# A change to a kernel

A Trainium2 kernel in raw Bass. Each change is traced through the code before it is run; then its result is given, and at the end why.

## The inputs

The reference program's inputs, by name, type and shape:

~~~text
x: float32 [4, 512, 128]
ctx_1024: float32 [4, 77, 128]
mask_BxS2_bf0: bool [4, 77]
L0_attn_Wq: float32 [128, 128]
L0_attn_bq: float32 [128]
L0_attn_Wk: float32 [128, 128]
L0_attn_bk: float32 [128]
L0_attn_Wv: float32 [128, 128]
L0_attn_bv: float32 [128]
L0_attn_Wo: float32 [128, 128]
L0_attn_bo: float32 [128]
L0_xattn_Q_W: float32 [128, 128]
L0_xattn_K_W: float32 [128, 128]
L0_xattn_V_W: float32 [128, 128]
L0_ffn_wqkv: float32 [2, 128, 1536]
L0_ffn_q_scale: float32 [2, 64]
L0_ffn_k_scale: float32 [2, 64]
L0_ffn_wo: float32 [2, 512, 128]
L0_ffn_ln_g: float32 [2, 128]
L0_ffn_ln_b: float32 [2, 128]
L0_ffn_w1: float32 [2, 128, 682]
L0_ffn_b1: float32 [2, 682]
L0_ffn_w2: float32 [2, 341, 128]
L0_ffn_b2: float32 [2, 128]
L1_attn_Wq: float32 [16, 8, 8]
L1_attn_Wk: float32 [16, 8, 8]
L1_attn_Wv: float32 [16, 8, 8]
L1_attn_W_O: float32 [128, 128]
L1_xattn_Wk: float32 [128, 128]
L1_xattn_Wv: float32 [128, 128]
L1_xattn_bv: float32 [128]
L1_xattn_Wq: float32 [128, 128]
L1_xattn_bq: float32 [128]
L1_xattn_Wo: float32 [128, 128]
L1_xattn_bo: float32 [128]
L1_ffn_gate_W: float32 [128, 8]
L1_ffn_gate_b: float32 [8]
L1_ffn_W1: float32 [8, 128, 256]
L1_ffn_b1: float32 [8, 256]
L1_ffn_W2: float32 [8, 256, 128]
L1_ffn_b2: float32 [8, 128]
L1_ffn_ln_gamma: float32 [128]
L1_ffn_ln_beta: float32 [128]
L2_attn_Wq: float32 [128, 128]
L2_attn_Wk: float32 [128, 128]
L2_attn_Wv: float32 [128, 128]
L2_attn_Wo: float32 [128, 128]
L2_attn_bo: float32 [128]
L2_attn_wk_comp: float32 [16]
L2_attn_wv_comp: float32 [16]
L2_attn_pe: float32 [16, 128]
L2_attn_Wg: float32 [128, 3]
L2_attn_bg: float32 [3]
L2_xattn_W: float32 [128, 128]
L2_xattn_b: float32 [128]
L2_xattn_D: float32 [1, 128]
L2_ffn_w_gate: float32 [128, 8]
L2_ffn_w_noise: float32 [128, 8]
L2_ffn_Wd: float32 [8, 128, 64]
L2_ffn_bd: float32 [8, 64]
L2_ffn_Wu: float32 [8, 64, 128]
L2_ffn_bu: float32 [8, 128]
L3_attn_ln_w: float32 [128]
L3_attn_ln_b: float32 [128]
L3_attn_in_proj_w: float32 [128, 512]
L3_attn_in_proj_b: float32 [512]
L3_attn_conv_w: float32 [256, 4]
L3_attn_conv_b: float32 [256]
L3_attn_x_proj_w: float32 [256, 96]
L3_attn_dt_proj_w: float32 [64, 256]
L3_attn_dt_proj_b: float32 [256]
L3_attn_A_log: float32 [256, 16]
L3_attn_D: float32 [256]
L3_attn_out_proj_w: float32 [256, 128]
L3_attn_out_proj_b: float32 [128]
L3_xattn_in_proj_weight: float32 [384, 128]
L3_xattn_in_proj_bias: float32 [384]
L3_xattn_out_proj_weight: float32 [128, 128]
L3_xattn_out_proj_bias: float32 [128]
L3_xattn_lambda_q1: float32 [4]
L3_xattn_lambda_k1: float32 [4]
L3_xattn_lambda_q2: float32 [4]
L3_xattn_lambda_k2: float32 [4]
L3_ffn_w_gate: float32 [512, 128]
L3_ffn_w_up: float32 [512, 128]
L3_ffn_w_down: float32 [128, 512]
~~~

## The kernel

This version passes the check below. Parts that the changes do not touch are left out, as marked.

~~~python
from collections import Counter
import numpy as np
import concourse.bass as bass
from concourse import mybir
F32 = mybir.dt.float32
BF16 = mybir.dt.bfloat16
U32 = mybir.dt.uint32
U8 = mybir.dt.uint8
ALU = mybir.AluOpType
ACT = mybir.ActivationFunctionType
AX = mybir.AxisListType
P = 128
B = 4
T = 512
D = 128
NT = T // P
S2 = 77
NEG = -1.0e30
FAR = -(2.0 ** 100)
# ... lines 20 to 40 left out
def rotary_tables():
    half = np.arange(0, F0_HD, 2, dtype=np.float32)
# ... lines 43 to 55 left out
def rope_tables():
# ... lines 57 to 60 left out
    pair = (f % A2_HD) // 2
    c, s = np.cos(a)[:, pair].T, np.sin(a)[:, pair].T
    return c, s * np.where(f % 2 == 0, -1.0, 1.0)[:, None]
def halfwords(a):
    bits = np.ascontiguousarray(a, np.float32).view(np.uint32) >> 16
    return np.ascontiguousarray(bits[:, 0::2] | (bits[:, 1::2] << 16)).view(np.float32)
def constants():
# ... lines 68 to 98 left out
    c["a2_seen"] = np.where(np.concatenate(seen, 1), 0.0, NEG)
    c["query_id"] = q[:, None] + 32 * np.arange(A2_J)[None, :]
    i, j = (p % 32)[:, None], np.arange(4)[None, :]
    c["submap"] = np.where(i < 16, i // 4 == j, i == 16 + j)
    c = {k: np.ascontiguousarray(v, np.float32) for k, v in c.items()}
    j, q = np.arange(F0_WIN)[None, :], (p % F0_WIN)[:, None]
    own, before = j <= q, j >= q
# ... lines 106 to 112 stand in the diff
def blockdiag(w):
    out = np.zeros((D, D), w.dtype)
    for h in range(w.shape[0]):
        out[8 * h:8 * h + 8, 8 * h:8 * h + 8] = w[h]
    return out
def term_places():
    out = np.zeros((4, 32, 2, 2, 3, P), np.float32)
    for pair in range(2):
# ... lines 121 to 152 left out
def segments(a):
    c = constants()
    seg = {}
# ... lines 156 to 164 left out
    seg["l0_xattn"] = [("x0_wq", a["L0_xattn_Q_W"].T), ("x0_wk", a["L0_xattn_K_W"].T), ("x0_wv", a["L0_xattn_V_W"].T)]
# ... lines 166 to 172 left out
               (f"f0_w1{l}", a["L0_ffn_w1"][l]),
               (f"f0_b1a{l}", column(a["L0_ffn_b1"][l][:F0_HID])), (f"f0_b1g{l}", column(a["L0_ffn_b1"][l][F0_HID:])),
               (f"f0_w2{l}", chunks(a["L0_ffn_w2"][l])), (f"f0_b2{l}", rows(a["L0_ffn_b2"][l]))]
# ... lines 176 to 182 stand in the diff
    seg["l1_xattn"] = [("x1_wq", a["L1_xattn_Wq"].T), ("x1_wk", a["L1_xattn_Wk"].T), ("x1_wv", a["L1_xattn_Wv"].T),
                       ("x1_wo", a["L1_xattn_Wo"].T), ("x1_bq", column(a["L1_xattn_bq"])),
                       ("x1_bv", rows(a["L1_xattn_bv"])), ("x1_bo", rows(a["L1_xattn_bo"]))]
    b2 = np.zeros((2, 2 * M1_E, D), np.float32)
    for i in range(2):
        b2[i, i * M1_E:(i + 1) * M1_E] = a["L1_ffn_b2"]
    seg["l1_ffn"] = [("m1_wg", a["L1_ffn_gate_W"]), ("m1_bg", rows(a["L1_ffn_gate_b"])),
# ... lines 190 to 194 left out
    seg["l2_attn"] = [(k, c[k]) for k in ("rope_c", "rope_s", "query_id", "fourfold", "quadmask", "a2_seen")] + [
# ... lines 196 to 226 left out
def pack(a):
    where, pieces, parts, at = {}, {}, [], 0
# ... lines 229 to 250 left out
    def link(self, ins):
        self.step(ins)
        self.wait()
class Lane:
    def __init__(self, net, index):
        nc = net.nc
        self.net, self.index = net, index
# ... lines 258 to 267 left out
        self.normed = [nc.alloc_semaphore(f"lane{index}_{k}") for k in ("statistics", "variance", "deviation", "normed", "turned", "features")]
        self.area = net.take(SCRATCH)
        self.tiles = {}
        self.pool = [nc.alloc_semaphore(f"lane{index}_signal{i}") for i in range(SIGNALS)]
        self.count = [0] * SIGNALS
        self.done = nc.alloc_semaphore(f"lane{index}_done")
        self.finished = 0
        self.steps = [nc.alloc_semaphore(f"lane{index}_{e}_step") for e in ("scalar", "pool", "vector")]
# ... lines 276 to 279 left out
    def bank(self, i, lo=0, hi=512):
        return self.psum[:, 512 * i + lo:512 * i + hi]
    def finish(self, ins):
        ins.then_inc(self.done, 1)
class Signals:
    def __init__(self, lane):
        self.lane, self.names, self.start = lane, {}, list(lane.count)
    def index(self, name):
        if name not in self.names:
            self.names[name] = len(self.names)
        return self.names[name]
    def up(self, name):
        i = self.index(name)
        self.lane.count[i] += 1
        return self.lane.pool[i], 1
    def at(self, name, n):
        i = self.index(name)
        return self.lane.pool[i], self.start[i] + n
# ... lines 298 to 305 left out
        self.lane, self.stage, self.at = lane, stage, 0
# ... lines 307 to 315 left out
class Net:
    def __init__(self, nc, where, pieces):
        self.nc, self.where, self.next = nc, where, SBUF_LOW
# ... lines 319 to 330 left out
        self.spot, at = {}, 0
# ... lines 332 to 337 left out
        self.early = nc.alloc_sbuf_tensor_at("early", [P, pieces["prepare"][1] - pieces["prepare"][0]], F32,
                                             offset=self.lanes[1].area)
# ... lines 340 to 342 left out
        at, self.next = self.next, self.next + -(-size // 32) * 32
        assert self.next <= SBUF_HIGH
        return at
    def sb(self, name, shape, dt=F32):
        at = self.take(int(np.prod(shape[1:])) * {F32: 4, BF16: 2, U8: 1}[dt])
        return self.nc.alloc_sbuf_tensor_at(name, shape, dt, offset=at)
    def w(self, key, lo=0, hi=None):
        seg, at, n, r = self.where[key]
        lo, hi = at + lo, at + (n if hi is None else hi)
        if seg == "base":
            return self.base[0:r, lo:hi]
        if seg == "prepare":
            return self.early[0:r, lo:hi]
        return self.ring[0:r, self.spot[seg][0] + lo:self.spot[seg][0] + hi]
    def w16(self, key):
        return self.w(key).bitcast(BF16)
    def entry(self, ln, name, seg):
        waits = []
        for k in ("base", "rows", seg, *(["contexts"] if seg not in ("l0_attn", "prepare") else [])):
            if k in self.loaded and (ln.index, name, k) not in self.met:
                self.met.add((ln.index, name, k))
                waits.append((self.loaded[k], 48 if k == "contexts" else 16))
        if ln.index == 0 and seg[:2] == "l3" and (name, "tables") not in self.met:
            self.met.add((name, "tables"))
            waits.append((self.lanes[1].done, 1))
        return waits
class Entry:
# ... lines 370 to 372 left out
    def early(self, eng):
# ... lines 374 to 382 left out
def tile(t, n=P):
    return slice(t * n, (t + 1) * n)
def bc(ap, n):
    return ap.unsqueeze(1).to_broadcast([ap.shape[0], n, ap.shape[1]])
def bci(ap, n):
    return ap.unsqueeze(2).to_broadcast([ap.shape[0], ap.shape[1], n])
def by_tile(ap):
    return ap.rearrange("p (t d) -> p t d", t=NT)
# ... lines 391 to 396 left out
        last = v.bn_aggr(ln.mv[:, t, :], ln.bn[:, t, :])
# ... lines 398 to 403 left out
def norm_apply(ln, s, v, src, dst, tag=""):
# ... lines 405 to 407 left out
    for t in range(NT):
        v.tensor_scalar(dst[:, t, :], src[:, t, :], ln.mv[:, t, 0:1], ln.rstd[:, t:t + 1],
                        ALU.subtract, ALU.mult).then_inc(*s.up(tag + "norm_ready"))
def norm_tensor(ln, s, pe, bank, src, tag=""):
# ... lines 412 to 414 left out
        last = pe.transpose(bank[:, tile(t)], src[:, t, :], ln.net.w("ident"))
    last.then_inc(*s.up(tag + "normT_in_psum"))
class Norm:
    def __init__(self, net, ln, k, j, row):
        self.ln, self.k, self.j, self.x, self.xn = ln, k, j, net.x[:, row, :, :], ln.rows[k % 2]
        self.now, self.to_come = [], []
        self.statistics, self.variance, self.deviation, self.normed, self.turned, self.features = ln.normed
    def wait(self, eng, n=NT):
# ... lines 423 to 429 left out
    def tensor(self, pe, bank, norms):
        for m in norms:
            if m.j is not None:
                for t in range(NT):
                    yield
                    m.wait(pe, t + 1)
                    last = pe.transpose(bank[:, tile(t)], m.xn[:, t, :], m.ln.net.w("ident"))
                last.then_inc(m.turned, 1)
    def scalar(self, act, bank, norms):
        for m in norms:
            if m.j is not None:
                yield
                act.wait_ge(m.turned, m.j + 1)
                act.activation(m.ln.xnT[:, :], bank, ACT.Copy).then_inc(m.features, 1)
# ... lines 444 to 453 left out
    def apply(self, v, norms):
        for m in norms:
            ln = m.ln
            yield
            v.wait_ge(m.variance, m.k + 1)
            v.wait_ge(m.deviation, m.k + 1)
            for t in range(NT):
                v.tensor_scalar(m.xn[:, t, :], m.x[:, t, :], ln.next_mv[:, t, 0:1], ln.next_rstd[:, t:t + 1],
                                ALU.subtract, ALU.mult).then_inc(m.normed, 1)
# ... lines 463 to 473 left out
def l0_attn(net, ln, row, s, sb, enter):
    w, ps, x = net.w, ln.bank, net.x[:, row, :, :]
    norm = ln.norm
    G = 4
# ... lines 478 to 493 left out
    mx = sb("mx", [P, G])
# ... lines 495 to 500 left out
    scale = A0_HD ** -0.5
    score_bank, turn_bank = (1, 2), (0, 3)
    def tensor(pe):
# ... lines 504 to 538 left out
        for g in range(G + 1):
            if g < G:
# ... lines 541 to 543 left out
                pe.matmul(ps(score_bank[g % 2]), qsel[:, tile(g)], kT[:, :], start=True, stop=True)\
                  .then_inc(*s.up("scores_in_psum"))
# ... lines 546 to 552 left out
                    last = pe.transpose(ps(turn_bank[j % 2])[:, tile(t)], a[:, j, tile(t)], w("ident"))
# ... lines 554 to 603 left out
        st = ln.vec_steps
# ... lines 605 to 661 left out
def cross_attn(net, ln, row, s, sb, enter, wq, wk, wv=None, bq=None, bv=None, wo=None, bo=None, scale=1.0, relu=False, kd=None,
               masked=False):
    w, ps, x = net.w, ln.bank, net.x[:, row, :, :]
    norm = ln.norm
# ... lines 666 to 671 left out
    mx = sb("mx", [P, NT])
# ... lines 673 to 685 left out
        pe.matmul(ps(1, 0, S2), w(wk), ctxT, start=True, stop=True).then_inc(*s.up("k_in_psum"))
# ... lines 687 to 704 left out
            last = pe.transpose(ps(2)[0:S2, tile(t)], a[:, t, :], w("ident"))
# ... lines 706 to 748 left out
    def vector(v):
        enter(v)
        st = ln.vec_steps
# ... lines 752 to 765 left out
        if masked:
            v.wait_ge(*s.at("scores_in_psum", 1))
# ... lines 768 to 770 left out
        else:
            v.wait_ge(*s.at("scores_in_psum", 1))
            st.link(v.tensor_reduce(mx[:, :], scores, AX.X, ALU.max))
        v.tensor_scalar(nmx[:, :], mx[:, :], -scale, None, ALU.mult).then_inc(*s.up("max_ready"))
# ... lines 775 to 787 left out
def f0_attn(net, ln, row, s, sb, enter, l):
    w, ps, x = net.w, ln.bank, net.x[:, row, :, :]
    norm = ln.norm
    y = norm.xn
    HB, W = F0_HB, T // F0_WIN
# ... lines 793 to 795 left out
    va = sb("va", [P, NT, F0_IN])
    vb = sb("vb", [P, NT, F0_IN])
    mx = sb("mx", [P, W, HB])
# ... lines 799 to 809 left out
    half = (slice(0, 64), slice(64, P))
# ... lines 811 to 817 left out
    def tensor(pe):
# ... lines 819 to 822 left out
                last = pe.transpose(ps(0)[:, tile(t)], y[:, t, :], w("ident"))
# ... lines 824 to 830 left out
        def values(t):
# ... lines 832 to 852 left out
        def scores(c):
# ... lines 854 to 859 left out
            bank = ps(c % 2).rearrange("p (b k) -> p b k", b=HB)
            pe.matmul(bank, net.w16("ident16"), bc(band[:, 1 + c % 2 if c else 0, :], HB), start=True, stop=False)
            for hb in range(HB):
                for e in range(2):
                    apart = T // 2 if c % 2 else T // 2 - F0_WIN
                    first = hb * T + F0_WIN * t
                    if c:
                        keys = kT[half[e], first:first + 2 * apart].rearrange("p (h k) -> p h k", h=2)[:, :, 0:F0_WIN]
                        to = bank[half[e], hb, :].rearrange("p (h k) -> p h k", h=2)
                    else:
                        keys, to = kT[half[e], first:first + F0_WIN], bank[half[e], hb, 0:F0_WIN]
                    last = pe.matmul(to, qT[half[e], hb, block(c)], keys, start=False, stop=(hb == HB - 1))
            last.then_inc(*s.up("scores_in_psum"))
        def turn(c):
            yield
            pe.wait_ge(*s.at("probs_ready", c + 1))
            if c >= 1:
                pe.wait_ge(*s.at("aT_ready", c))
            for hb in range(HB):
                last = pe.transpose(ps(2)[:, tile(hb)], a[:, c % 3, hb, :], w("ident"))
            last.then_inc(*s.up("aT_in_psum"))
        def apply(c):
            t = c // 2
            yield
            pe.wait_ge(*s.at("aT_ready", c + 1))
            if c == 0:
                pe.wait_ge(*s.landed("vb_ready", 2))
            if c % 2 == 0 and t >= 1:
                pe.wait_ge(*s.at("oT_ready", t))
            for hb in range(HB):
                for e in range(2):
                    f = slice((2 * hb + e) * F0_HD, (2 * hb + e + 1) * F0_HD)
                    last = pe.matmul(ps(3)[half[e], P * hb + 64 * (c % 2):P * hb + 64 * (c % 2) + 64], (va if c % 2 else vb)[:, t, f],
                                     aT[:, c % 2, hb, half[e]], start=True, stop=True)
            last.then_inc(*s.up("blocks_done"))
# ... lines 895 to 908 left out
    def scalar(act):
# ... lines 910 to 925 left out
        def inverse(k):
            yield
            act.wait_ge(*s.at("log_ready", HB * (k + 1)))
            act.activation(rn[:, HB * k:HB * (k + 1), :], rn[:, HB * k:HB * (k + 1), :], ACT.Exp, scale=-0.5).then_inc(*s.up("rn_ready"))
# ... lines 930 to 941 left out
        for t in range(NT):
            yield
            act.wait_ge(*s.at("va_in_psum", t + 1))
            act.activation(va[:, t, :], ps(t % 2), ACT.Copy).then_inc(*s.up("va_ready"))
        for i in range(W + 3):
# ... lines 947 to 959 left out
            if i < W:
                act.wait_ge(*s.at("shifted", i + 1))
                act.activation(a[:, i % 3, :, :], a[:, i % 3, :, :], ACT.Exp, scale=8.0).then_inc(*s.up("exp_ready"))
# ... lines 963 to 976 left out
    def vector(v_):
        enter(v_)
        st = ln.vec_steps
# ... lines 980 to 982 left out
        def scale(n):
# ... lines 984 to 1006 left out
        for i in range(W + 1):
# ... lines 1008 to 1013 left out
            if i < W:
                bank = ps(i % 2).rearrange("p (b k) -> p b k", b=HB)
                yield
                v_.wait_ge(*s.at("scores_in_psum", i + 1))
# ... lines 1018 to 1021 left out
                v_.tensor_tensor(a[:, i % 3, :, :], bank, bci(mx[:, i, :], P), ALU.subtract).then_inc(*s.up("shifted"))
# ... lines 1023 to 1025 left out
    def sync(sp):
# ... lines 1027 to 1037 left out
        sp.dma_start(vb[0:64, :, :], va[0:64, :, :]).then_inc(*s.lands("vb_ready"))
        sp.dma_start(vb[64:P, 1:NT, :], va[64:P, 0:NT - 1, :]).then_inc(*s.lands("vb_ready"))
    return tensor, scalar, gpsimd, vector, sync
def f0_mlp(net, ln, row, s, sb, enter, l):
    w, ps, x = net.w, ln.bank, net.x[:, row, :, :]
    norm = ln.norm
# ... lines 1044 to 1056 left out
        yield from norm_tensor(ln, s, pe, ps(1), src=hn)
# ... lines 1058 to 1080 left out
    def scalar(act):
        enter(act)
        act.activation(h[:, :, 0:64], y[:, :, 0:64], ACT.Copy).then_inc(*s.up("shifted_ready"))
        yield
        act.wait_ge(*s.at("shift_in_psum", 1))
        act.activation(h[:, :, 64:D], ps(0, 0, NT * 64).rearrange("p (t d) -> p t d", t=NT), ACT.Copy)\
           .then_inc(*s.up("shifted_ready"))
        yield
        act.wait_ge(*s.at("normT_in_psum", 1))
        act.activation(hT[:, :], ps(1), ACT.Identity, bias=w(f"f0_b{l}"), scale=w(f"f0_g{l}")).then_inc(*s.up("hT_ready"))
        for c, (_, n) in enumerate(F0_CH):
            yield
            act.wait_ge(*s.at("gate_in_psum", c + 1))
            act.activation(gate[0:n, c, :], ps(gate_bank[c])[0:n, :], ACT.Gelu, bias=w(f"f0_b1g{l}", c, c + 1)[0:n, :])\
               .then_inc(*s.up("gate_ready"))
        yield from norm.scalar(act, ps(1), norm.to_come)
# ... lines 1097 to 1100 left out
    def vector(v):
        enter(v)
        st = ln.vec_steps
# ... lines 1104 to 1118 left out
        if l < F0_L - 1:
            ln.finish(v.tensor_tensor(y[:, :, :], y[:, :, :], by_tile(ps(0)), ALU.add))
        else:
            st.link(v.tensor_tensor(y[:, :, :], y[:, :, :], by_tile(ps(0)), ALU.add))
            ln.finish(v.tensor_tensor(x, x, y[:, :, :], ALU.add))
    return tensor, scalar, gpsimd, vector
def l1_attn(net, ln, row, s, sb, enter):
# ... lines 1126 to 1132 stand in the diff
    part = {"q": sb("q_parts", [P, 3, T], BF16), "k": sb("k_parts", [P, 3, T], BF16)}
    rest = sb("rest", [P, 2, T])
# ... lines 1135 to 1149 stand in the diff
        enter.early(pe)
        norm.wait_features(pe)
        pe.matmul(ps(1), w("a1_wq"), ln.xnT[:, :], start=True, stop=True).then_inc(*s.up("qk_in_psum"))
# ... lines 1153 to 1161 left out
        for n in range(4):
# ... lines 1163 to 1166 left out
            for i in range(3):
                for j in range(SETS):
                    last = pe.matmul(ps(j), places[group[j], n // 2, n % 2, i, :], part["qk"[n % 2]][group[j], i, :],
                                     start=(i == 0), stop=(i == 2))
            last.then_inc(*s.up("placed_in_psum"))
# ... lines 1172 to 1229 stand in the diff
            last = pe.matmul(ps(0)[:, tile(t)], cat[:, 32 * t:32 * t + 32, :].rearrange("p e c -> p (e c)"),
                             w("a1_wo"), start=True, stop=True)
        last.then_inc(*s.up("y_in_psum"))
    def scalar(act):
        enter(act)
        for i, name in enumerate("qk"):
            yield
            act.wait_ge(*s.at("qk_in_psum", i + 1))
            act.activation(part[name][:, 0, :], ps(1 + i), ACT.Copy).then_inc(*s.up("first_parts"))
        yield
        act.wait_ge(*s.at("v_in_psum", 1))
        act.wait_ge(*s.at("va_filled", 1))
        act.activation(va[:, :, :, 0:A1_HD], ps(3).rearrange("p (t h d) -> p t h d", t=NT, h=A1_H), ACT.Copy)\
           .then_inc(*s.up("va_ready"))
        for i, name in enumerate("qk"):
            yield
            act.wait_ge(*s.at("rest_ready", i + 1))
            act.activation(part[name][:, 1, :], rest[:, i, :], ACT.Copy).then_inc(*s.up("second_parts"))
        for n in range(4):
            yield
# ... lines 1250 to 1278 stand in the diff
            g.tensor_tensor(part[name][:, 2, :], rest[:, i, :], part[name][:, 1, :], ALU.subtract).then_inc(*s.up("third_parts"))
        yield from norm.gpsimd(g)
    def vector(v):
        enter(v)
        st = ln.vec_steps
        for i, name in enumerate("qk"):
            yield
            v.wait_ge(*s.at("first_parts", i + 1))
            v.scalar_tensor_tensor(out=rest[:, i, :], in0=part[name][:, 0, :], scalar=-1.0, in1=ps(1 + i), op0=ALU.mult, op1=ALU.add)\
             .then_inc(*s.up("rest_ready"))
        for n in range(4):
            yield
            v.wait_ge(*s.at("placed_in_psum", n + 1))
            to = ops[:, SETS + n // 2:2 * SETS:2, n % 2, :]
            if n % 2:
                ins = v.tensor_scalar(to, banks(2, 2), w("a1_lift", n // 2, n // 2 + 1), None, ALU.add)
            else:
                ins = v.tensor_copy(to, banks(2, 2))
            ins.then_inc(*s.up("high_placed"))
# ... lines 1298 to 1332 stand in the diff
        ln.finish(v.tensor_tensor(x, x, by_tile(ps(0)), ALU.add))
    return tensor, scalar, gpsimd, vector
def top2(net, v, st, values, sel, top, topi, topf):
    for t in range(NT):
        st.step(v.max(top[:, t, :], values[:, t, :]))
    st.wait()
    for t in range(NT):
        st.step(v.max_index(topi[:, t, :], top[:, t, :], values[:, t, :]))
# ... lines 1341 to 1343 left out
        last = v.tensor_tensor(sel[:, :, i, :], net.w("iota8").rearrange("p (t e) -> p t e", t=NT), bci(topf[:, :, i], 8), ALU.is_equal)
        st.step(last)
    st.wait()
def l1_ffn(net, ln, row, s, sb, enter):
    w, ps, x = net.w, ln.bank, net.x[:, row, :, :]
    norm = ln.norm
# ... lines 1350 to 1353 left out
    mx = sb("mx", [P, NT])
# ... lines 1355 to 1383 left out
                    last = pe.transpose(ps(3)[:, tile(t)], boost[:, t, :], w("ident"))
# ... lines 1385 to 1401 left out
                        last = pe.transpose(ps(3)[0:2 * E, tile(t)], sel[:, t, :, :].rearrange("p i e -> p (i e)"), w("ident"))
# ... lines 1403 to 1424 left out
    def scalar(act):
        enter(act)
        for i in range(2):
# ... lines 1428 to 1431 left out
            for e in range(E + 1):
# ... lines 1433 to 1442 left out
                if n == 1 and i == 0:
                    act.wait_ge(*s.at("logits_shifted", 1))
                    act.activation(gate[:, :, :], lg[:, :, :], ACT.Exp).then_inc(*s.up("gate_exp"))
# ... lines 1446 to 1453 left out
        yield from norm_pool(ln, s, g, tag="out_")
    def vector(v):
        enter(v)
        st = ln.vec_steps
        def logits():
# ... lines 1459 to 1462 left out
            v.tensor_tensor(lg[:, :, :], lg[:, :, :], bci(mx[:, :], E), ALU.subtract).then_inc(*s.up("logits_shifted"))
# ... lines 1464 to 1484 left out
        def add_bias(i):
# ... lines 1486 to 1488 left out
            v.tensor_tensor(eo[:, i, :, :], eo[:, i, :, :], by_tile(ps(3)), ALU.add).then_inc(*s.up("bias_added"))
# ... lines 1490 to 1511 left out
        yield from norm_stats(ln, s, v, res, tag="out_")
        yield from norm_apply(ln, s, v, res, boost, tag="out_")
# ... lines 1514 to 1520 left out
def l2_attn(net, ln, row, s, sb, enter):
    w, ps, x = net.w, ln.bank, net.x[:, row, :, :]
    norm = ln.norm
    J, C, GR = A2_J, A2_C, 4
    NG = J // GR
    scale = A2_HD ** -0.5
# ... lines 1527 to 1553 left out
    mx = sb("mx", [P, GR * 4, 3])
# ... lines 1555 to 1561 left out
    def tensor(pe):
# ... lines 1563 to 1581 left out
            last = pe.transpose(ps(3)[:, tile(t)], kp[:, 32 + t * P:32 + (t + 1) * P], w("ident"))
# ... lines 1583 to 1629 left out
        def scores(j):
# ... lines 1631 to 1636 left out
            last.then_inc(*s.up("scores_in_psum"))
        def turn(j):
            yield
            pe.wait_ge(*s.at("probs_ready", j // GR + 1))
            if j >= 1:
                pe.wait_ge(*s.at("pT_ready", j))
            for g in range(4):
                last = pe.transpose(ps(2)[0:C, tile(g)], sc[:, (j // GR) % 2, j % GR, g, :], w("ident"))
            last.then_inc(*s.up("pT_in_psum"))
        def values(j):
# ... lines 1647 to 1669 left out
    def scalar(act):
# ... lines 1671 to 1674 left out
        act.activation(vtok, by_tile(ps(3)), ACT.Copy).then_inc(*s.up("vtok_ready"))
        yield
        act.wait_ge(*s.at("ktok_in_psum", 1))
        act.activation(ktok, by_tile(ps(3)), ACT.Copy).then_inc(*s.up("ktok_ready"))
# ... lines 1679 to 1681 left out
        act.activation(kall[:, :, 64:64 + A2_NB], bc(ps(0, 0, A2_NB), J), ACT.Copy).then_inc(*s.up("comp_ready"))
# ... lines 1683 to 1693 left out
        act.activation(kall[:, :, 64 + A2_NB:C], bc(ps(0, 0, A2_M), J), ACT.Copy).then_inc(*s.up("keys_ready"))
# ... lines 1695 to 1699 left out
        act.activation(gl[:, :, :], gl[:, :, :], ACT.Exp).then_inc(*s.up("gates_exp"))
# ... lines 1701 to 1705 left out
        for i in range(J + 5):
# ... lines 1707 to 1713 left out
            if i % GR == GR - 1 and i < J:
# ... lines 1715 to 1717 left out
                act.activation(sc[:, g % 2, :, :, :], sc[:, g % 2, :, :, :], ACT.Exp, scale=scale).then_inc(*s.up("exp_ready"))
        yield from norm.scalar(act, ps(1), norm.to_come)
    def gpsimd(g_):
        enter(g_)
        g_.memset(kp[:, 0:32], 0.0).then_inc(*s.up("pad_ready"))
        def spread(j):
            yield
            if j >= 2:
                g_.wait_ge(*s.at("scores_in_psum", j - 1))
# ... lines 1727 to 1744 left out
        st = ln.vec_steps
# ... lines 1746 to 1767 left out
        st.link(v.scalar_tensor_tensor(out=pos[:, :].rearrange("p (k m) -> p k m", k=A2_TOP), in0=bci(topf[:, 0:A2_TOP], A2_SB),
                                       scalar=float(A2_CB), in1=bc(w("iota", 0, A2_SB), A2_TOP), op0=ALU.mult, op1=ALU.add))
# ... lines 1770 to 1861 left out
    w, ps, x = net.w, ln.bank, net.x[:, row, :, :]
    norm = ln.norm
# ... lines 1864 to 1899 left out
            last = pe.transpose(ps(2)[0:E, tile(t)], gate[:, t, :], w("ident"))
# ... lines 1901 to 1914 left out
    def scalar(act):
        enter(act)
        for c in range(C):
            yield
            act.wait_ge(*s.at("hidden_in_psum", c + 1))
            act.activation(h[:, c, :], ps(hidden_bank[c]), ACT.Relu, bias=w("m2_bd", c, c + 1)).then_inc(*s.up("hidden_ready"))
        yield from norm.scalar(act, ps(0), norm.to_come)
        yield
        act.wait_ge(*s.at("top_shifted", 1))
        act.activation(g2[:, :, :], g2[:, :, :], ACT.Exp).then_inc(*s.up("top_exp"))
        yield
        act.wait_ge(*s.at("gateT_in_psum", 1))
        act.activation(gateT[:, :], ps(2)[0:E, :], ACT.Copy).then_inc(*s.up("gateT_ready"))
# ... lines 1928 to 1932 left out
        st = ln.vec_steps
# ... lines 1934 to 1945 left out
        st.link(v.scalar_tensor_tensor(out=g2[:, :, :], in0=g2[:, :, :], scalar=0.5, in1=bci(rden[:, :], 2), op0=ALU.mult, op1=ALU.mult))
# ... lines 1947 to 1958 left out
def l3_attn(net, ln, row, s, sb, enter):
    w, ps, x = net.w, ln.bank, net.x[:, row, :, :]
    norm = ln.norm
    C, NS, R = A3_C, A3_N, A3_R
# ... lines 1963 to 1987 left out
        yield from norm_tensor(ln, s, pe, ps(0), src=hn, tag="inner_")
# ... lines 1989 to 2026 left out
                    pe.matmul(ps(2 + c), w("ident"), hc[:, c, :], start=(n == 1), stop=(n == NS)).then_inc(*s.up("state_added"))
# ... lines 2028 to 2040 left out
        st = ln.act_steps
        yield
        act.wait_ge(*s.at("inner_normT_in_psum", 1))
        act.activation(hT, ps(0), ACT.Identity, bias=w("a3_b"), scale=w("a3_g")).then_inc(*s.up("hT_ready"))
# ... lines 2045 to 2091 left out
        yield from norm_pool(ln, s, g, tag="inner_")
# ... lines 2093 to 2109 left out
        st = ln.vec_steps
        yield
        norm.wait(v)
        yield from norm_stats(ln, s, v, norm.xn, tag="inner_")
        yield from norm_apply(ln, s, v, norm.xn, hn, tag="inner_")
# ... lines 2115 to 2124 left out
        st.link(v.scalar_tensor_tensor(out=bc3, in0=part[:, :], scalar=w("a3_parts", 0, 1)[0:96, :], in1=bc3, op0=ALU.mult, op1=ALU.add))
# ... lines 2126 to 2173 left out
def l3_xattn(net, ln, row, s, sb, enter):
    w, ps, x = net.w, ln.bank, net.x[:, row, :, :]
    norm = ln.norm
    ctxT = net.ctxT[:, row, :]
    H, R, TOP = X3_H, 4, 16
    STEPS, FILLS = 4 * NT, H // 2
    scale = X3_SD ** -0.5
    ops = sb("operands", [P, 2, T])
# ... lines 2182 to 2184 left out
    va = sb("va", [S2, 2, H, 32])
    mp = sb("mp", [P, NT, 2, R, 32])
    ex = sb("ex", [S2, 4, 2, T])
    oS = sb("oS", [P, 2, T])
# ... lines 2189 to 2192 left out
    group = [slice(32 * r, 32 * r + 32) for r in range(R)]
    def banks(first, n):
        return ln.psum[:, 512 * first:512 * (first + n)].rearrange("p (e k) -> p e k", e=n)
# ... lines 2196 to 2198 left out
    def tensor(pe):
# ... lines 2200 to 2227 left out
                last = pe.transpose(ps(i)[:, tile(t)], mp[:, t, i, :, :].rearrange("p r c -> p (r c)"), w("ident"))
            last.then_inc(*s.up("maxima_in_psum"))
        def keyed(g):
            i, e, a, _ = fill(g // 2)
            yield
            if g == 0:
                pe.wait_ge(*s.at("maxima_ready", 2))
            else:
                pe.wait_ge(*s.at("exp_done", g))
            for b in range(2):
                last = pe.matmul(ps(b)[0:S2, :], km[group[2 * e + b], i, 2 * a + g % 2, :], ops[group[2 * e + b], i, :], start=True, stop=True)
            last.then_inc(*s.up("keyed_in_psum"))
        def apply(n):
            h = fill(n)[3]
            yield
            pe.wait_ge(*s.at("exp_done", 2 * n + 2))
            if n >= 1:
                pe.wait_ge(*s.at("oS_ready", n))
            for b in range(2):
                for half in range(2):
                    last = pe.matmul(ps(3)[group[2 * b + half], :], va[:, half, h + 2 * b, :], ex[:, (2 * n + half) % 4, b, :],
                                     start=True, stop=True)
            last.then_inc(*s.up("applied"))
        def heads(n):
            yield
            pe.wait_ge(*s.at("oS_ready", n + 1))
            if n >= 1:
                pe.wait_ge(*s.at("cat_ready", n))
            for t in range(NT):
                last = pe.transpose(ps(2)[:, tile(t)], oS[:, n % 2, tile(t)], w("ident"))
            last.then_inc(*s.up("heads_in_psum"))
# ... lines 2259 to 2271 left out
            last = pe.transpose(ps(1)[:, tile(t)], cat[:, t, :, :].rearrange("p h d -> p (h d)"), w("ident"))
# ... lines 2273 to 2293 left out
            act.activation(oS[:, n % 2, :], ps(3), ACT.Copy).then_inc(*s.up("oS_ready"))
# ... lines 2295 to 2320 left out
    def vector(v):
        enter(v)
        st = ln.vec_steps
# ... lines 2324 to 2328 left out
        values = vt[:, :].rearrange("p (h d) -> p h d", h=H)
# ... lines 2330 to 2343 left out
            v.tensor_tensor(ops[:, i, :], ops[:, i, :], ps(i), ALU.add).then_inc(*s.up("maxima_ready"))
# ... lines 2345 to 2353 left out
            v.tensor_tensor(cat[:, :, h:h + 3:2, :], parts[:, :, 0:R:2, :], parts[:, :, 1:R:2, :], ALU.add).then_inc(*s.up("cat_ready"))
# ... lines 2355 to 2360 left out
def l3_ffn(net, ln, row, s, sb, enter):
    w, ps, x = net.w, ln.bank, net.x[:, row, :, :]
    norm = ln.norm
# ... lines 2364 to 2367 left out
    mx = sb("mx", [P, NT])
# ... lines 2369 to 2381 left out
    ident16 = net.w16("ident16")
# ... lines 2383 to 2413 left out
    def scalar(act):
        enter(act)
        yield
        act.wait_ge(*s.at("xqT_in_psum", 1))
        act.activation(xqT[:, :], ps(2).bitcast(BF16)[:, 0:T], ACT.Copy).then_inc(*s.up("xqT_ready"))
        yield
        act.wait_ge(*s.at("factors_ready", 1))
        for t in range(NT + 1):
            yield
            if t < NT:
                act.wait_ge(*s.at("gate_in_psum", t + 1))
                if t >= 2:
                    act.wait_ge(*s.at("products_ready", t - 1))
                act.activation(g[:, t % 2, :], ps(0), ACT.Silu, scale=fg[:, t:t + 1]).then_inc(*s.up("gate_ready"))
            yield
            if t >= 1:
                act.wait_ge(*s.at("pT_in_psum", t))
                if t >= 3:
                    act.wait_ge(*s.at("y_in_psum", t - 2))
                act.activation(pT[:, (t - 1) % 2, :], ps(2).bitcast(BF16)[:, 0:F3_IN], ACT.Copy).then_inc(*s.up("pT_ready"))
# ... lines 2434 to 2438 left out
        st = ln.vec_steps
# ... lines 2440 to 2484 left out
    w, ps = net.w, ln.bank
    norm = ln.norm
# ... lines 2487 to 2494 left out
    def tensor(pe):
        enter(pe)
        yield from norm.tensor(pe, ps(1), norm.to_come)
        yield
        pe.wait_ge(*s.at("absum_ready", 1))
        pe.matmul(ps(0, 0, 3), w("ones"), absum[:, :], start=True, stop=True).then_inc(*s.up("total_in_psum"))
    def scalar(act):
        enter(act)
        act.activation(net.a3[:, :, :], w("a3_alog").rearrange("p (c n) -> p c n", c=A3_C), ACT.Exp).then_inc(*s.up("a3_exp"))
        yield
        act.wait_ge(*s.at("a3_exp", 1))
        act.activation(net.a3[:, :, :], net.a3[:, :, :], ACT.Copy, scale=-1.0).then_inc(*s.up("a3_ready"))
        yield
        act.wait_ge(*s.at("lambda_sums", 1))
        act.activation(lexp[:, :], lsum[:, :], ACT.Exp).then_inc(*s.up("lambda_exp"))
        yield from norm.scalar(act, ps(1), norm.to_come)
# ... lines 2511 to 2516 left out
        st = ln.vec_steps
# ... lines 2518 to 2538 left out
def stage_list():
    f0 = [("l0_ffn", f, dict(l=l)) for l in range(F0_L) for f in (f0_attn, f0_mlp)]
    return [
# ... lines 2542 to 2545 left out
        [("l1_xattn", cross_attn, dict(wq="x1_wq", wk="x1_wk", wv="x1_wv", bq="x1_bq", bv="x1_bv", wo="x1_wo", bo="x1_bo",
                                       scale=D ** -0.5))],
# ... lines 2548 to 2580 left out
        earlier = [j for j in names[:i] if net.spot[j][0] < hi and lo < net.spot[j][1]]
# ... lines 2582 to 2590 left out
    last = sorted((max(n for n, u in enumerate(units) if u[3] == row), i, row)
                  for i, units in enumerate(plans) for row in range(i, B, 2))
# ... lines 2593 to 2603 left out
    def then_inc(self, sem, n):
        self.log.append(("signal", sem, n, self.delay))
# ... lines 2606 to 2611 left out
    def wait_ge(self, sem, n):
        self.log.append(("wait", sem, n))
    def sem_inc(self, sem, n):
        self.work(0.05).then_inc(sem, n)
    def matmul(self, out, lhsT, rhs, start, stop):
        rows = lhsT.shape[0]
        share = 0.3 if rows <= 32 else 0.6 if rows <= 64 else 1.0
        return self.work(0.05 + share * width(out) * (0.0006 if rhs.dtype == BF16 else 0.0018))
    def transpose(self, out, in_, identity):
        return self.work(0.06 + 0.0009 * width(out))
    def activation(self, out, in_, func, bias=0.0, scale=1.0, accum_out=None):
        return self.work(0.18 + 0.00084 * width(out) + (0.2 if accum_out is not None else 0.0))
    def tensor_tensor(self, out, in0, in1, op):
        return self.work(0.16 + 0.00104 * width(out))
    def tensor_scalar(self, out, in0, scalar1, scalar2, op0, op1=None):
        return self.work(0.18 + 0.00104 * width(out))
    def scalar_tensor_tensor(self, out, in0, scalar, in1, op0, op1):
        return self.work(0.2 + 0.0011 * width(out))
# ... lines 2630 to 2633 left out
    def tensor_reduce(self, out, in_, axis, op, apply_absolute_value=False):
        return self.work(0.16 + 0.00104 * width(in_))
# ... lines 2636 to 2639 left out
    def memset(self, out, value):
        return self.work(0.16 + 0.0006 * width(out))
# ... lines 2642 to 2654 left out
    def tensor_tensor(self, out, in0, in1, op):
        return self.work(0.25 + 0.002 * width(out))
    def tensor_scalar(self, out, in0, scalar1, scalar2, op0, op1=None):
        return self.work(0.25 + 0.002 * width(out))
# ... lines 2659 to 2732 left out
def run_lanes(net, plans, packed, pieces):
# ... lines 2734 to 2740 left out
    first = Meter()
# ... lines 2742 to 2770 left out
def kernel(**inputs):
# ... lines 2772 to 2774 left out
    packed, where, pieces = pack(a)
# ... lines 2776 to 2788 left out
~~~

## The check

Each version is built for the chip and then run in the instruction-level simulator with its race detector on. The run must end, and the outputs must be finite and agree with the reference within bounds. A version can fail by a data race, a semaphore race, a deadlock, NaN or inf, wrong values, a read of memory that it has not written, or a refusal by the build. The simulator fills memory that was never written with NaN and refuses most reads of bytes that still belong to an earlier tile.

## Change 1, to the kernel above

~~~diff
--- before.py
+++ after.py
@@ -106,7 +106,7 @@
     c["band16"] = halfwords(np.where(np.concatenate([own, before & False, own, before, before, own], 1), 0.0, FAR))
     c["ident16"] = halfwords(np.eye(P))
     c["later16"] = halfwords(np.where(p[None, :] <= p[:, None], 0.0, FAR))
-    c["laterT16"] = halfwords(np.where(p[None, :] >= p[:, None], 0.0, FAR))
+    c["laterT"] = np.ascontiguousarray(np.where(p[None, :] >= p[:, None], 3.0e38, 0.0), np.float32)
     c["places16"] = halfwords(term_places())
     c["part16"] = halfwords((p[:, None] % 32 == np.arange(32)[None, :]) & (p[:, None] < 96))
     return c
@@ -176,7 +176,7 @@
     seg["l0_ffn"] = f0
     row = np.arange(P)
     lift = np.stack([(row % 64 - 32 * (1 - pair)) // 2 == 12 for pair in range(2)], 1).astype(np.float32)
-    seg["l1_attn"] = [(k, c[k]) for k in ("later16", "laterT16", "places16")] + [
+    seg["l1_attn"] = [(k, c[k]) for k in ("later16", "laterT", "places16")] + [
         ("a1_lift", lift),
         ("a1_wq", blockdiag(a["L1_attn_Wq"])), ("a1_wk", blockdiag(a["L1_attn_Wk"])),
         ("a1_wv", blockdiag(a["L1_attn_Wv"])), ("a1_wo", a["L1_attn_W_O"])]
@@ -1126,7 +1126,6 @@
     w, ps, x = net.w, ln.bank, net.x[:, row, :, :]
     norm = ln.norm
     SETS, R = A1_H // 4, 4
-    PAIRS = 2 * NT
     ORDER = list(range(NT))[::-1]
     LIFT = 24
     scale = A1_HD ** -0.5
@@ -1135,15 +1134,36 @@
     ops = sb("operands", [P, 2 * SETS, 2, T], BF16)
     va = sb("va", [P, NT, A1_H, 32])
     mx = sb("mx", [P, SETS, NT, R])
-    mp = sb("mp", [P, NT, R, 32], BF16)
-    ex = sb("ex", [P, 2, R, T])
-    oS = sb("oS", [P, T])
+    mp = sb("mp", [P, SETS, NT, R, 32], BF16)
+    STEPS, SLOTS = 10, 8
+    ex = sb("ex", [P, SLOTS, T])
+    oS = rest
     rden = sb("rden", [P, SETS, NT, R])
     cat = sb("cat", [P, D, NT])
     group = [slice(32 * r, 32 * r + 32) for r in range(R)]
     half = [slice(64 * e, 64 * e + 64) for e in range(2)]
     late = (1, 3, 0, 2)
     places = net.w16("places16").rearrange("p (h m i r) -> p h m i r", h=2, m=2, i=3)
+    users = []
+    for j in range(SETS):
+        users += [(j, i) for i in range(4)] + ([("heads", j - 1)] if j else []) + [(j, i) for i in range(4, STEPS)]
+    users.append(("heads", SETS - 1))
+    def turn(user):
+        return ps(users.index(user) % 3)
+    def wait_turn(pe, user):
+        n = users.index(user) - 3
+        if n < 0:
+            pe.wait_ge(*s.at("maxima_ready", n + 4))
+        else:
+            j, i = users[n]
+            if j == "heads":
+                pe.wait_ge(*s.at("cat_ready", i + 1))
+            else:
+                pe.wait_ge(*s.at("exp_done", STEPS * j + i + 1))
+    def slot(j, i):
+        return (STEPS * j + i) % SLOTS
+    def maxima(j):
+        return ps(j).bitcast(BF16)[:, 0:T]
     def banks(first, n):
         return ln.psum[:, 512 * first:512 * (first + n)].rearrange("p (e k) -> p e k", e=n)
     def tensor(pe):
@@ -1172,58 +1192,80 @@
         def heads(j):
             yield
             pe.wait_ge(*s.at("oS_ready", j + 1))
+            wait_turn(pe, ("heads", j))
             for t in range(NT):
-                last = pe.transpose(ps(2)[:, tile(t)], oS[:, tile(t)], w("ident"))
+                last = pe.transpose(turn(("heads", j))[:, tile(t)], oS[:, j % 2, tile(t)], w("ident"))
             last.then_inc(*s.up("heads_in_psum"))
-        def apply(j, kt):
-            yield
-            pe.wait_ge(*s.at("exp_done", PAIRS * j + 2 * kt + 2))
-            for r in range(R):
-                last = pe.matmul(ps(3)[group[r], P * kt:T], va[:, kt, R * j + r, :], ex[:, kt % 2, r, 0:T - P * kt],
-                                 start=(kt == 0), stop=(kt == NT - 1))
+        def product(j, r, kt, values):
+            return pe.matmul(ps(3)[group[r], P * kt:T], va[:, kt, R * j + r, :], values, start=(kt == 0), stop=(kt == 2))
+        def apply(j, k):
+            yield
+            pe.wait_ge(*s.at("later_only", 8 * j + (2, 6, 8)[k]))
+            if k == 0:
+                if j >= 1:
+                    pe.wait_ge(*s.at("oS_ready", j))
+                else:
+                    pe.wait_ge(*s.at("maxima_ready", SETS))
+                for r in range(R):
+                    last = product(j, r, 0, ex[:, slot(j, r), :])
+            elif k == 1:
+                for r in range(R):
+                    product(j, r, 1, ex[:, slot(j, 4 + r), 0:3 * P])
+                for r in range(R):
+                    last = product(j, r, 3, ex[:, slot(j, 4 + r), 3 * P:T])
+            else:
+                for r in range(R):
+                    at = 2 * P * (r // 2)
+                    last = product(j, r, 2, ex[:, slot(j, 8 + r % 2), at:at + 2 * P])
             last.then_inc(*s.up("applied"))
+        def keyed(j, i):
+            yield
+            wait_turn(pe, (j, i))
+            if i == 0:
+                pe.wait_ge(*s.at("maxima_ready", j + 1))
+            at = 0
+            for r, kt in [(i, 0)] if i < 4 else [(i - 4, 1), (i - 4, 3)] if i < 8 else [(i - 8, 2), (i - 6, 2)]:
+                e, p, n = r % 2, 2 * j + r // 2, T - P * kt
+                last = pe.matmul(turn((j, i))[:, at:at + n], ops[half[e], p, 1, tile(kt)], ops[half[e], p, 0, P * kt:T], start=True, stop=True)
+                at += n
+            last.then_inc(*s.up("keyed_in_psum"))
         yield
         pe.wait_ge(*s.at("low_placed", 4))
         pe.wait_ge(*s.at("high_placed", 4))
+        for n in range(2 * NT * SETS):
+            j, g, b = n // (2 * NT), n // 2 % NT, n % 2
+            t, to = ORDER[g], P * (ORDER[g] + 1)
+            yield
+            if n >= 2:
+                pe.wait_ge(*s.at("row_max", n - 1))
+            for bank in (2 * b, 2 * b + 1):
+                r = late.index(bank)
+                early, p = group[bank ^ 1], 2 * j + r // 2
+                pe.matmul(ps(bank, 0, to), ops[early, p, 0, tile(t)], ops[early, p, 1, 0:to], start=True, stop=False)
+            for bank in (2 * b, 2 * b + 1):
+                last = pe.matmul(ps(bank, to - P, to), net.w16("ident16"), net.w16("later16"), start=False, stop=True)
+            last.then_inc(*s.up("scores_in_psum"))
+        yield
+        pe.wait_ge(*s.at("mp_ready", 1))
         for j in range(SETS):
-            if j >= 1:
-                yield from heads(j - 1)
-                yield
-                pe.wait_ge(*s.at("cat_ready", j))
-            for g in range(NT):
-                t, n = ORDER[g], P * (ORDER[g] + 1)
-                yield
-                if g >= 1:
-                    pe.wait_ge(*s.at("row_max", NT * j + g))
-                for r in range(R):
-                    early, p = group[late[r] ^ 1], 2 * j + r // 2
-                    pe.matmul(ps(late[r], 0, n), ops[early, p, 0, tile(t)], ops[early, p, 1, 0:n], start=True, stop=False)
-                for r in range(R):
-                    last = pe.matmul(ps(r, n - P, n), net.w16("ident16"), net.w16("later16"), start=False, stop=True)
-                last.then_inc(*s.up("scores_in_psum"))
-            yield
-            pe.wait_ge(*s.at("mp_ready", j + 1))
             for t in range(NT):
-                last = pe.transpose(ps(0).bitcast(BF16)[:, tile(t)], mp[:, t, :, :].rearrange("p r c -> p (r c)"), net.w16("ident16"))
+                last = pe.transpose(maxima(j)[:, tile(t)], mp[:, j, t, :, :].rearrange("p r c -> p (r c)"), net.w16("ident16"))
             last.then_inc(*s.up("maxima_in_psum"))
-            yield
-            pe.wait_ge(*s.at("maxima_ready", j + 1))
-            for g in range(PAIRS):
-                kt, p = g // 2, 2 * j + g % 2
-                n = T - P * kt
-                yield
-                if g >= 1:
-                    pe.wait_ge(*s.at("exp_done", PAIRS * j + g))
-                for e in range(2):
-                    pe.matmul(ps(e, 0, n), ops[half[e], p, 1, tile(kt)], ops[half[e], p, 0, P * kt:T], start=True, stop=False)
-                for e in range(2):
-                    last = pe.matmul(ps(e, 0, P), net.w16("ident16"), net.w16("laterT16"), start=False, stop=True)
-                last.then_inc(*s.up("keyed_in_psum"))
-                if g % 2 == 0 and kt >= 1:
-                    yield from apply(j, kt - 1)
-            yield from apply(j, NT - 1)
+        for j in range(SETS):
+            for i in range(STEPS):
+                if j >= 1 and i == 0:
+                    yield from apply(j - 1, 1)
+                if j >= 1 and i == 2:
+                    yield from apply(j - 1, 2)
+                if j >= 1 and i == 4:
+                    yield from heads(j - 1)
+                if i == 6:
+                    yield from apply(j, 0)
+                yield from keyed(j, i)
+        yield from apply(SETS - 1, 1)
+        yield from apply(SETS - 1, 2)
+        yield from norm.tensor(pe, ps(2), norm.to_come)
         yield from heads(SETS - 1)
-        yield from norm.tensor(pe, ps(1), norm.to_come)
         yield
         pe.wait_ge(*s.at("cat_ready", SETS))
         for t in range(NT):
@@ -1250,29 +1292,31 @@
             act.wait_ge(*s.at("placed_in_psum", n + 1))
             act.activation(ops[:, n // 2:SETS:2, n % 2, :], banks(0, 2), ACT.Identity,
                            bias=w("a1_lift", n // 2, n // 2 + 1) if n % 2 else 0.0).then_inc(*s.up("low_placed"))
+        def output(j):
+            yield
+            act.wait_ge(*s.at("applied", 3 * (j + 1)))
+            if j >= 2:
+                act.wait_ge(*s.at("heads_in_psum", j - 1))
+            act.activation(oS[:, j % 2, :], ps(3), ACT.Copy).then_inc(*s.up("oS_ready"))
         for j in range(SETS):
-            for g in range(PAIRS):
-                kt = g // 2
+            for i in range(STEPS):
+                if j >= 1 and i == 2:
+                    yield from output(j - 1)
                 yield
-                act.wait_ge(*s.at("keyed_in_psum", PAIRS * j + g + 1))
-                if kt >= 2 and g % 2 == 0:
-                    act.wait_ge(*s.at("applied", NT * j + kt - 1))
-                h = 2 * (g % 2)
-                act.activation(ex[:, kt % 2, h:h + 2, 0:T - P * kt], banks(0, 2)[:, :, 0:T - P * kt], ACT.Exp, scale=scale)\
-                   .then_inc(*s.up("exp_done"))
-            yield
-            act.wait_ge(*s.at("applied", NT * (j + 1)))
-            if j >= 1:
-                act.wait_ge(*s.at("heads_in_psum", j))
-            act.activation(oS[:, :], ps(3), ACT.Copy).then_inc(*s.up("oS_ready"))
-        yield from norm.scalar(act, ps(1), norm.to_come)
+                act.wait_ge(*s.at("keyed_in_psum", STEPS * j + i + 1))
+                if STEPS * j + i >= SLOTS:
+                    was, kind = divmod(STEPS * j + i - SLOTS, STEPS)
+                    act.wait_ge(*s.at("applied", 3 * was + kind // 4 + 1))
+                act.activation(ex[:, slot(j, i), :], turn((j, i)), ACT.Exp, scale=scale).then_inc(*s.up("exp_done"))
+        yield from output(SETS - 1)
+        yield from norm.scalar(act, ps(2), norm.to_come)
     def gpsimd(g):
         enter(g)
         g.memset(va[:, :, :, A1_HD + 1:32], 0.0).then_inc(*s.up("va_zeroed"))
         g.memset(va[:, :, :, A1_HD:A1_HD + 1], 1.0).then_inc(*s.up("va_zeroed"))
         yield
         g.wait_ge(*s.at("va_zeroed", 2))
-        g.memset(mp[:, :, :, :], 0.0).then_inc(*s.up("va_filled"))
+        g.memset(mp[:, :, :, :, :], 0.0).then_inc(*s.up("va_filled"))
         for i, name in enumerate("qk"):
             yield
             g.wait_ge(*s.at("second_parts", i + 1))
@@ -1298,35 +1342,44 @@
         def finish(j):
             yield
             v.wait_ge(*s.at("heads_in_psum", j + 1))
-            heads = ps(2).rearrange("p (t r f) -> p t r f", t=NT, r=R)
+            heads = turn(("heads", j)).rearrange("p (t r f) -> p t r f", t=NT, r=R)
             st.link(v.reciprocal(rden[:, j, :, :], heads[:, :, :, A1_HD]))
             for t in range(NT):
                 last = v.tensor_tensor(cat[:, 32 * j:32 * j + 32, t].rearrange("p (r d) -> p r d", r=R),
                                        heads[:, t, :, 0:A1_HD], bci(rden[:, j, t, :], A1_HD), ALU.mult)
             last.then_inc(*s.up("cat_ready"))
+        def keep_later(j, i):
+            yield
+            v.wait_ge(*s.at("exp_done", STEPS * j + i + 1))
+            if i < 4:
+                first = ex[:, slot(j, i - 1):slot(j, i) + 1, 0:P]
+            else:
+                first = by_tile(ex[:, slot(j, i), :])[:, 0:NT:3 if i < 8 else 2, :]
+            v.tensor_tensor(first, first, bc(w("laterT"), 2), ALU.min).then_inc(*s.up("later_only"))
+        for n in range(2 * NT * SETS):
+            j, g, b = n // (2 * NT), n // 2 % NT, n % 2
+            t, to = ORDER[g], P * (ORDER[g] + 1)
+            yield
+            v.wait_ge(*s.at("scores_in_psum", n + 1))
+            v.tensor_reduce(mx[:, j, t, 2 * b:2 * b + 2], banks(2 * b, 2)[:, :, 0:to], AX.X, ALU.max).then_inc(*s.up("row_max"))
         yield
         v.wait_ge(*s.at("va_filled", 1))
+        v.wait_ge(*s.at("row_max", 2 * NT * SETS))
+        st.link(v.tensor_scalar(mp[:, :, :, :, LIFT], mx[:, :, :, :], -1.0, None, ALU.mult))
+        v.scalar_tensor_tensor(out=mp[:, :, :, :, LIFT + 1], in0=mx[:, :, :, :], scalar=-1.0, in1=mp[:, :, :, :, LIFT],
+                               op0=ALU.mult, op1=ALU.subtract).then_inc(*s.up("mp_ready"))
         for j in range(SETS):
-            if j >= 1:
-                yield from finish(j - 1)
+            yield
+            v.wait_ge(*s.at("maxima_in_psum", j + 1))
+            pair = ops[:, 2 * j:2 * j + 2, 0, :]
+            v.tensor_tensor(pair, pair, bc(maxima(j), 2), ALU.add).then_inc(*s.up("maxima_ready"))
+        for j in range(SETS):
             if j == 2:
                 yield from norm.vector(v)
-            for g in range(NT):
-                t, n = ORDER[g], P * (ORDER[g] + 1)
-                yield
-                v.wait_ge(*s.at("scores_in_psum", NT * j + g + 1))
-                v.tensor_reduce(mx[:, j, t, :], banks(0, R)[:, :, 0:n], AX.X, ALU.max).then_inc(*s.up("row_max"))
-            yield
-            v.wait_ge(*s.at("row_max", NT * (j + 1)))
-            if j >= 1:
-                v.wait_ge(*s.at("maxima_ready", j))
-            st.link(v.tensor_scalar(mp[:, :, :, LIFT], mx[:, j, :, :], -1.0, None, ALU.mult))
-            v.scalar_tensor_tensor(out=mp[:, :, :, LIFT + 1], in0=mx[:, j, :, :], scalar=-1.0, in1=mp[:, :, :, LIFT],
-                                   op0=ALU.mult, op1=ALU.subtract).then_inc(*s.up("mp_ready"))
-            yield
-            v.wait_ge(*s.at("maxima_in_psum", j + 1))
-            pair = ops[:, 2 * j:2 * j + 2, 0, :]
-            v.tensor_tensor(pair, pair, bc(ps(0).bitcast(BF16)[:, 0:T], 2), ALU.add).then_inc(*s.up("maxima_ready"))
+            for i in (1, 3, 4, 5, 6, 7, 8, 9):
+                if j >= 1 and i == 4:
+                    yield from finish(j - 1)
+                yield from keep_later(j, i)
         yield from finish(SETS - 1)
         yield
         v.wait_ge(*s.at("y_in_psum", 1))
~~~

### Trace

1. Hunks in order.
- `laterT16` (bf16, 0/FAR) becomes `laterT` (fp32, 3e38/0); the segment key follows.
- `PAIRS` goes. `mp` gains a SETS axis, `ex` becomes [P, 8, T], and `oS = rest`.
- New helpers: `users`, `turn` (banks 0 to 2), `wait_turn`, `slot`, `maxima(j)` = bank j.
- Tensor: all scores run first in bank pairs, then all maxima transposes, then `keyed`/`apply`/`heads`. The norm moves to `ps(2)`.
- Scalar: `output(j)`, and one exp per step.
- GpSimd: a wider memset.
- Vector: `keep_later`, hoisted row maxima, one `mp` write, four `pair` additions.

2. Constants. `32 * j` columns of `cat` over D = 128 and `banks(2, 2)` for the high sets give SETS = 4. `users` has 40 + 4 = 44 entries: (0,i) at i; (1,0..3) at 10..13; heads 0 at 14; (1,4..9) at 15..20; (3,9) at 42; heads 3 at 43.

3. Space. `ex` stays at 4096 fp32 per partition. `mp` grows from 1 KiB to 4 KiB, the old `oS` returns 2 KiB, and `laterT` grows by 256 bytes. The net growth is small, and SCRATCH is left out.

4. Score phase. Step n writes banks 2b and 2b+1 after `row_max` n−1, which is the reduce of step n−2 on the same pair. n = 0 and 1 follow `low_placed` 4 and `high_placed` 4. Does `mx` keep its meaning? The old code reduced `banks(0, R)`, indexed by bank, and the new code writes `mx[..., 2b:2b+2]` from `banks(2b, 2)`, also by bank. `r = late.index(bank)` gives `group[bank ^ 1]` and p = 2j + r//2, identical to before. Each bank gets its own start and then the mask.

5. `mp` and maxima. Vector waits for `va_filled` 1 and `row_max` 32, links the first write, then raises `mp_ready`. The transposes into banks 0 to 3 wait on it, so all score reads are finished. Addition j waits for `maxima_in_psum` j+1 and reads bank j while PE writes bank j+1. The additions write `ops[..., 0, :]`, last read by score matmuls that precede `scores_in_psum` 32.

6. First uses of the turn banks. User 0 has n = −3 and waits for `maxima_ready` 1 (bank 0 read). User 1 waits for 2 (bank 1) and user 2 for 3 (bank 2). `apply(0,0)` waits for 4 before writing bank 3. The operands p = 2j, 2j+1 are covered by `maxima_ready` j+1 at i = 0.

7. Later turns. User 3 waits for `exp_done` 1. Heads 0 (index 14, bank 2) waits on (1,1), `exp_done` 12. Index 17, (1,6), waits for `cat_ready` 1. Every keyed step fills 512 columns: 512; 384 + 128; 256 + 256. A second `start=True` in the same bank clears bits only, as the Trainium skill page "PSUM — Partial Sum Buffer" states, and nothing accumulates there. Steps 8 and 9 pair r = 0,2 and r = 1,3, so both matmuls of a bank use the same `half[e]`; no two row tiles share a bank within a step.

8. Masking. `keep_later` runs for i = 1, 3 (slots i−1..i, columns 0:128), then one slot each. `slot(j,0)` = 0, 2, 4, 6, so the pairs (0,1), (2,3), (4,5), (6,7), and for j = 3 also (0,1), never wrap. For i = 4..7 tiles 0 and 3 are the diagonals of kt 1 and 3; for i = 8, 9 they are tiles 0 and 2. There are 8 signals per set. Counts 2, 6, 8 cover steps 0–3, 4–7 and 8–9, matching `(2, 6, 8)[k]`.

9. `ex` reuse. The exp at m = 10j+i waits for `applied` 3·was + kind//4 + 1 for step m−8. At m = 8: kind 0, count 1. At m = 12: kind 4, count 2. At m = 16: kind 8, count 3. At m = 39: (3,1), count 10. Each names the apply that read that slot, and that apply waited for the mask.

10. Bank 3 accumulation. The order is kt 0 (start, columns 0:512, quadrant r), kt 1, kt 3, then kt 2 with stop. All columns have their bits set by kt 0. The slices are `0:384` into 128:512, `384:512` into 384:512, and slot 8 + r%2 at 256·(r//2), which agrees with `keyed`. `apply(j,0)` waits for `oS_ready` j. `output(j)` waits for `applied` 3(j+1) and, from j = 2, for `heads_in_psum` j−1, the read of the same `oS` half.

11. `oS = rest`. `rest` was last read by scalar (`second_parts`) and by the GpSimd subtraction (`third_parts`). The placing matmuls read `part[..., 2, :]`; their wait stands in lines left out. `output(0)` lies behind `placed_in_psum` through `low_placed`, so the order follows from that data dependency. The name is the same tensor.

12. Deadlock. `apply(0,1)` needs `later_only` 6, hence `exp_done` 8, available. `apply(0,2)`, before `keyed(1,2)`, needs `exp_done` 10. Scalar does exp 10 and 11, then `output(0)` waits for `applied` 3, which PE reaches without exp 12. `heads(0)` needs `oS_ready` 1 and `exp_done` 12. Vector `keep_later(1,3)` needs `exp_done` 14, from `keyed(1,3)`, issued before `heads(0)`. `finish(0)` then frees (1,6). `apply(1,0)` needs count 10, reached before `finish(0)`. The bodies of `norm.vector` and `norm.gpsimd` are left out. No cycle appears.

13. Tail. `norm.tensor` writes bank 2, last used by index 41, (3,8). `apply(3,2)` waited for `later_only` 32, which followed `exp_done` 40, so the read is done. Heads 2 is index 36 (bank 0), and index 39 waited for `cat_ready` 3. Heads 3 uses bank 1 after `exp_done` 38. The output matmul into bank 0 follows `exp_done` 40 and `cat_ready` 4. Scalar reads bank 2 while vector reads bank 1. With `m.j` None nothing is written.

14. Values. The mask used to be added before the exp; now the diagonal blocks are exponentiated unmasked. Can `exp(scale·(s − max))` overflow for a later key? The maximum is taken over permitted keys only, so the argument can be positive. Overflow needs more than about 88, with scale = 8^−0.5, a raw gap of about 250 on normalised inputs. As arithmetic alone, +inf would be replaced by 0 through `min` with 0, since exp is non-negative, and permitted entries sit below 3e38. The weights are not given, so an intermediate inf is possible but unlikely. The pattern `p[None] >= p[:, None]` keeps query ≥ key as before.

15. Same-engine neighbours. Consecutive `keep_later` calls touch different slots. Two exps to one slot are ordered through `applied`. `bc(w("laterT"), 2)` is a fp32 SBUF operand from partition 0, like `first`. Consecutive keyed steps from different row halves go to different banks. The signal count rises by one (`later_only`); SIGNALS is left out.

16. Weighing. Every reused bank and slot has a wait that names its last reader, and the counts agree over first, middle and last trips. The riskiest new access is the exp overwriting an `ex` slot, closed by `act.wait_ge(*s.at("applied", 3 * was + kind // 4 + 1))`. The residual risks are scratch or signal limits in unseen lines and an unmasked overflow. The forecast is a pass.

Verdict before the run: it passes the check (chance of passing: 72 in 100).

### Result

The version passed the check. It also gave the right result on a Trainium2 chip.

## Why change 1 passed

A near version failed with a data race:

~~~text
PsumBankConflict: PSUM bank conflict (core 0): DVE READ(lane0_banks) and the earlier PE WRITE(lane0_banks) both use PSUM bank 3, partitions 0-31, and nothing orders them: the earlier instruction is PE instruction #2553 and engine DVE is only synchronized with PE instructions through #2549.
Prior Instruction I-7931 :  PE Matmult out=[dt.bfloat16@lane0_banks_set+3968:[[4096, 128], [1, 128]]] in=[dt.bfloat16@base_53_set+2728:[[2856, 128], [1, 128]], dt.bfloat16@l1_attn_lane0_mp_140_set+896:[[2048, 128], [1, 128]]] start_tensor_calc=True stop_tensor_calc=True is_transpose=True tile_size=(128, 128) tile_position=(0, 0)  update:S[lane0_signal11]++1
[cut]
~~~

From that version to this one:

~~~diff
--- before.py
+++ after.py
@@ -1153,7 +1153,7 @@
     def wait_turn(pe, user):
         n = users.index(user) - 3
-        if n == -1:
-            pe.wait_ge(*s.at("maxima_ready", SETS))
-        elif n >= 0:
+        if n < 0:
+            pe.wait_ge(*s.at("maxima_ready", n + 4))
+        else:
             j, i = users[n]
             if j == "heads":
@@ -1164,6 +1164,5 @@
         return (STEPS * j + i) % SLOTS
     def maxima(j):
-        at = T * (j % 2)
-        return ps(3 - j // 2).bitcast(BF16)[:, at:at + T]
+        return ps(j).bitcast(BF16)[:, 0:T]
     def banks(first, n):
         return ln.psum[:, 512 * first:512 * (first + n)].rearrange("p (e k) -> p e k", e=n)
@@ -1206,4 +1205,6 @@
                 if j >= 1:
                     pe.wait_ge(*s.at("oS_ready", j))
+                else:
+                    pe.wait_ge(*s.at("maxima_ready", SETS))
                 for r in range(R):
                     last = product(j, r, 0, ex[:, slot(j, r), :])
@@ -1221,5 +1222,6 @@
             yield
             wait_turn(pe, (j, i))
-            pe.wait_ge(*s.at("maxima_ready", j + 1))
+            if i == 0:
+                pe.wait_ge(*s.at("maxima_ready", j + 1))
             at = 0
             for r, kt in [(i, 0)] if i < 4 else [(i - 4, 1), (i - 4, 3)] if i < 8 else [(i - 8, 2), (i - 6, 2)]:
~~~

The tightest place is the hand-over of the row maxima through PSUM. TensorE issues the transposes for all sets in a row after one wait on `mp_ready`, while VectorE starts addition j as soon as `maxima_in_psum` reaches j + 1. So VectorE reads set j while TensorE may still write set j + 1.

The Trainium skill page "PSUM — Partial Sum Buffer" states that two engines in one bank and quadrant at once collide, even at different columns.

The near version packed two sets per bank: `ps(3 - j // 2)` at offset `T * (j % 2)` put sets 0 and 1 in bank 3. The message names a VectorE read of bank 3 and an unordered bf16 transpose from `mp`, I-7931. Its input offset 896 is 512 + 3·128, tile 3 of set 1. The reader is addition 0, which waits only for set 0's transposes; addition 1 waits for the signal that I-7931 raises, and the message has VectorE synchronized only through PE instruction #2549, before the write at #2553.

The passing line `return ps(j).bitcast(BF16)[:, 0:T]` gives each set its own bank. That occupies banks 0 to 3, so the change also resets the waits of their next writers. `maxima_ready` at `n + 4` gives 1, 2, 3 for banks 0, 1, 2, and `apply(0, 0)` waits for `SETS` = 4 before writing bank 3. Dropping these waits was not run.

The trace in hindsight. Step 5 decided it: addition j reads bank j while TensorE writes bank j + 1. Step 6 closed the reuse of those banks. 

Step 2 inferred SETS = 4, and step 3 lacked SCRATCH. Step 11 rested on a left-out wait before the placing matmuls. Step 12 lacked `norm.vector`, and step 15 lacked SIGNALS.

The pass settles space, signal count and the `oS = rest` ordering. It settles step 14's overflow doubt only for the check's inputs. Step 16 ranked the `ex` overwrite riskiest; the near run failed on the maxima banks instead.

To carry over. When several results are written to PSUM in one run and another engine reads each on its own signal, check that the result being read and the one still being written lie in different banks or quadrants, not just different columns. After moving such results to other banks, recount the wait before each bank's next writer.
